# A change to a kernel

A Trainium2 kernel in raw Bass. Each change is traced through the code before it is run; then its result is given, and at the end why.

## The inputs

From the reference program:

~~~python
kernel_name = 'mk_adaln_d1_jaxref_r4_f7cf9a'
~~~

The reference program's inputs, by name, type and shape:

~~~text
L0_attn_x: float32 [4, 1024, 512]
L0_attn_ln1_g: float32 [512]
L0_attn_ln1_b: float32 [512]
L0_attn_ln2_g: float32 [512]
L0_attn_ln2_b: float32 [512]
L0_attn_tm_w: float32 [512]
L0_attn_tm_u: float32 [512]
L0_attn_tm_mu_r: float32 [512]
L0_attn_tm_mu_k: float32 [512]
L0_attn_tm_mu_v: float32 [512]
L0_attn_tm_Wr: float32 [512, 512]
L0_attn_tm_Wk: float32 [512, 512]
L0_attn_tm_Wv: float32 [512, 512]
L0_attn_tm_Wout: float32 [512, 512]
L0_attn_cm_mu_r: float32 [512]
L0_attn_cm_mu_k: float32 [512]
L0_attn_cm_Wr: float32 [512, 512]
L0_attn_cm_Wk: float32 [512, 512]
L0_attn_cm_Wv: float32 [512, 512]
L0_ffn_Wr: float32 [8, 512]
L0_ffn_Wg: float32 [8, 352, 512]
L0_ffn_Wu: float32 [8, 352, 512]
L0_ffn_Wd: float32 [8, 512, 352]
L0_ffn_Wsg: float32 [704, 512]
L0_ffn_Wsu: float32 [704, 512]
L0_ffn_Wsd: float32 [512, 704]
L0_c: float32 [4, 512]
L0_wmod: float32 [512, 3072]
~~~

## The kernel

This version passes the check below. Parts that the changes do not touch are left out, as marked.

~~~python
import math
from contextlib import ExitStack
import concourse.bass as bass
from concourse import mybir
ALU = mybir.AluOpType
ACT = mybir.ActivationFunctionType
AX = mybir.AxisListType
F32 = mybir.dt.float32
F32R = mybir.dt.float32r
I32 = mybir.dt.int32
P = 128
D = 512
C = D // P
B, T = 4, 1024
N = B * T
NT = N // P
TPB = T // P
EPS = 1e-5
E = 8
# ... lines 20 to 27 left out
NJ = NPAIR + NSINGLE
FU = 15
SPLIT = 19
# ... lines 31 to 36 left out
XS_ROWS = E * REGION + SPARE
GROUPS = [(0, 8), (8, 8), (16, 8), (24, 4), (28, 4)]
GT = max(size for _, size in GROUPS)
# ... lines 40 to 46 left out
        self.sem = sem
        self.at = {name: i + 1 for i, name in enumerate(names)}
    def done(self, n, name):
        return self.sem, n * len(self.at) + self.at[name]
# ... lines 51 to 53 left out
    def done(self, n, name):
        return self.sem_of[name], n + 1
class Tile:
    def __init__(self, pair, offset, count, first=0):
        self.pair, self.offset, self.count, self.first = pair, offset, count, first
# ... lines 59 to 75 left out
assert sum(is_single(j) for j in range(NJ)) == NSINGLE and not is_single(NJ - 1)
EARLY0 = 2 * FU
ROUTED0 = 2 * SPLIT
# ... lines 79 to 168 left out
    done = -lead
# ... lines 170 to 173 left out
        done = max(done, CHANNEL_UP_TO[n])
# ... lines 175 to 212 left out
def build(nc, io, out):
# ... lines 214 to 217 left out
    mod_d = scratch("mod_rows", [B, 6 * D])
# ... lines 219 to 223 left out
    xs_d = scratch("expert_in_rows", [XS_ROWS, D])
    ys_d = scratch("expert_out_rows", [NU * P, D])
    ctx = ExitStack()
    with ctx:
        def sem(name):
            return ctx.enter_context(nc.semaphore(name))
        def pair_of_sems(name):
            return [sem(f"{name}{p}") for p in range(2)]
        def steps(name, *names):
            return Steps(sem(name), *names)
        def flat(ap):
            return ap.rearrange("p a b -> p (a b)")
# ... lines 236 to 243 left out
        row_of_tile = tables.put("row_of_tile", [P, NJ], I32)
# ... lines 245 to 257 left out
        single_from = after_vecs.put("single_from", [P, 1, E])
# ... lines 259 to 277 left out
        first = w1_shelf
# ... lines 279 to 312 left out
        second = Shelf(nc, w1_at)
# ... lines 314 to 332 left out
        second.at = max(second.at, w1_at + 8 * 4 * C * D + 4 * (2 * D + D + 8 * D))
# ... lines 334 to 354 left out
        assert second.at <= route_at
        routing = Shelf(nc, route_at)
        slots = routing.put("slots", [P, 2, NT], I32)
        w1 = routing.put("w1", [P, NT, 1])
        w2 = routing.put("w2", [P, NT, 1])
        route = {name: routing.put("route_" + name, [P, GT, E]) for name in ("iota", "ex", "sc", "oh1", "oh2")}
        slot_f = Shelf(nc, routing.at - 2 * 4 * GT * E).put("slot_f", [P, 2 * NT, 1])
        out_slots = Shelf(nc, routing.at - 4 * GT * E).put("out_slots", [P, 2, NT], I32)
        assert GT * E == 2 * NT
# ... lines 364 to 367 left out
        region = routing.put("region", [P, 1, E])
# ... lines 369 to 371 left out
        assert routing.at <= kept_at
# ... lines 373 to 377 left out
        assert made.at <= sc_at + 4 * 2 * D
# ... lines 379 to 386 left out
        mod3 = third.put("mod3", [P, B, D])
        y_rows = third.put("y_rows", [P, 2, D])
        assert third.at <= w1_at
# ... lines 390 to 392 left out
        assert fourth.at <= route_at
        temp = Shelf(nc, w2_at + 4 * RAW)
        count = {name: temp.put("count_" + name, [P, 1, E]) for name in ("total", "padded", "even", "paired", "single", "pair_end", "single_end")}
# ... lines 396 to 404 left out
        row_f = temp.put("row_f", [P, NJ, 1])
        assert temp.at <= w2_at + 4 * (2 * RAW - D)
# ... lines 407 to 419 left out
        mod_t_in = pair_of_sems("mod_t_in")
        gb_in = sem("gb_in")
        x_in = pair_of_sems("x_in")
        h_out = pair_of_sems("h_out")
        hin_in = pair_of_sems("hin_in")
        x2_out = pair_of_sems("x2_out")
        x2_in = pair_of_sems("x2_in")
        x2r_in = pair_of_sems("x2r_in")
        xr_in = pair_of_sems("xr_in")
        xres_out = pair_of_sems("xres_out")
        h3_out = pair_of_sems("h3_out")
# ... lines 431 to 434 left out
        rs_out = sem("rs_out")
        fb_in = pair_of_sems("fb_in")
        zero_out = sem("zero_out")
        raw_gu_in = pair_of_sems("raw_gu_in")
        raw_dn_in = pair_of_sems("raw_dn_in")
        mod3_in = sem("mod3_in")
        sx_in = pair_of_sems("sx_in")
        sr_in = pair_of_sems("sr_in")
        sc_in = pair_of_sems("sc_in")
        sc_out = pair_of_sems("sc_out")
        sc_last_in = pair_of_sems("sc_last_in")
        sc_last_out = sem("sc_last_out")
        pad_out = sem("pad_out")
        tail_out = sem("tail_out")
        ex_in = pair_of_sems("ex_in")
        ys_out = pair_of_sems("ys_out")
        y1_in = pair_of_sems("y1_in")
        y2_in = pair_of_sems("y2_in")
        final_out = pair_of_sems("final_out")
# ... lines 454 to 490 left out
        tk_pe = steps("tk_pe", "turned", "cv")
# ... lines 492 to 508 left out
        pads_zero = sem("pads_zero")
        dn_pad = sem("dn_pad")
        raw_pad = sem("raw_pad")
        hid_pad = sem("hid_pad")
        route_vec = sem("route_vec")
        route_exp = sem("route_exp")
        route_pe = sem("route_pe")
        route_done = sem("route_done")
# ... lines 517 to 560 left out
        def mod_t_ready(t):
            batch = t.n // TPB
# ... lines 563 to 565 left out
                eng.wait_ge(h_out[p], 16 * (NT // 2))
        MOD_AT = [1, 2, 7, 8, 9, 14]
        MOD_DONE = MOD_AT[-1]
# ... lines 569 to 574 stand in the diff
        def load_raw_gu(sp, i, gu_rows):
            sp.dma_start(raw[i][:, 0:C * GU], gu_rows).then_inc(raw_gu_in[i], 16)
        def load_raw_dn(sp, i, dn_rows):
# ... lines 578 to 582 left out
        def wait_a2(eng):
            eng.wait_ge(*lg_vec.done(NT - 1, "copied"))
            for p in range(2):
                eng.wait_ge(xres_out[p], 16 * (NT // 2))
                eng.wait_ge(h3_out[p], 16 * (NT // 2))
# ... lines 588 to 593 left out
        def _(sp):
# ... lines 595 to 604 left out
            def store_mod(m):
                sp.wait_ge(mod_vec, MOD_AT[m])
                sp.dma_start(mod_d[:, m * D:(m + 1) * D], mod_rows[m]).then_inc(mod_out, 16)
# ... lines 608 to 620 left out
            for b in range(B):
                sp.dma_start(flat(mod1[:, b]), mod_d[b, 0:2 * D].partition_broadcast(P)).then_inc(mod1_in, 16)
# ... lines 623 to 628 left out
            sp.dma_start(u_bc[:], io["u"].partition_broadcast(P)).then_inc(u_in, 16)
# ... lines 630 to 635 left out
            def load_x(t):
                if t.pair is None and t.n < 3:
                    return
                row = sp.snap(t.n * P) if t.pair is not None else t.n * P
                if t.back(2).real():
                    sp.wait_ge(*lnh_vec.done(t.back(2).n, "scaled"))
                sp.dma_start(x_t[:, t.p, :], x_d[bass.ds(row, P), :]).then_inc(x_in[t.p], 16)
            def store_h(t):
                row = sp.snap(t.n * P) if t.pair is not None else t.n * P
                sp.wait_ge(*lnh_vec.done(t.n, "h"))
                sp.dma_start(h_d[bass.ds(row, P), :], h_t[:, t.p, :]).then_inc(h_out[t.p], 16)
            def spare_rows(t):
                if t.only(1):
                    for first in range(E * REGION, XS_ROWS, P):
                        sp.dma_start(xs_d[first:first + P, :], zero_rows[:]).then_inc(zero_out, 16)
            sp.wait_ge(zeroed, 1)
            def load_hin(t):
                row = sp.snap(t.n * P) if t.pair is not None else t.n * P
# ... lines 654 to 656 left out
                sp.dma_start(hin_t[:, t.p, :], h_d[bass.ds(row, P), :]).then_inc(hin_in[t.p], 16)
            def store_x2(t):
                row = sp.snap(t.n * P) if t.pair is not None else t.n * P
                sp.wait_ge(*x2_vec.done(t.n, "x2"))
                sp.dma_start(x2_d[bass.ds(row, P), :], hin_t[:, t.p, :]).then_inc(x2_out[t.p], 16)
            def load_x2(t):
                row = sp.snap(t.n * P) if t.pair is not None else t.n * P
# ... lines 664 to 666 left out
                sp.dma_start(x2_t[:, t.p, :], x2_d[bass.ds(row, P), :]).then_inc(x2_in[t.p], 16)
# ... lines 668 to 672 left out
            def load_shared_gu(i):
                sp.dma_start(flat(gu_in[i][:]), io["sh_gu"][i]).then_inc(sw_in[i], 16)
# ... lines 675 to 688 left out
            def load_gb(batch):
                sp.dma_start(gb_t[:], mod_d[batch, 5 * D:6 * D].partition_broadcast(P)).then_inc(gb_in, 16)
            def load_shared(t):
# ... lines 692 to 696 left out
                if t.pair is None and t.n == 2 * TPB + LAG + 1:
                    sp.wait_ge(*base_vec.done(TPB - 1, "gated"))
                    load_gb(1)
            def later_x2(t):
                if t.pair is not None or t.n >= 2:
                    load_x2(t)
            def load_mod(t):
                if t.n % TPB:
                    return
                batch = t.n // TPB
                if batch >= 2:
                    sp.wait_ge(*ln3_vec.done((batch - 1) * TPB - 1, "h3"))
                sp.dma_start(mod_t[:, batch % 2].rearrange("p a d -> p (a d)"),
                             mod_d[batch, 2 * D:5 * D].partition_broadcast(P)).then_inc(mod_t_in[batch % 2], 16)
# ... lines 711 to 737 left out
            def store_rs(v):
                if not 0 < v.n < 2 * FU or v.p:
# ... lines 740 to 744 left out
            def load_scattered(n):
                if n == 0:
                    sp.wait_ge(route_ones, 2)
                    sp.wait_ge(route_const, 4)
                if n >= 2:
                    sp.wait_ge(sc_out[n % 2], 32 * (n // 2))
                sp.wait_ge(h3_out[n % 2], 16 * (n // 2) + 16)
                sp.dma_start(sc_rows[:, n % 2, :], h3_d[n * P:(n + 1) * P, :]).then_inc(sc_in[n % 2], 16)
            def load_next_scattered(t):
                for n in scattered_at(t.n + 1):
                    load_scattered(n)
# ... lines 756 to 763 left out
            def time_step_and_gate_up(t):
                shared_gate_up(t)
                time_step(t)
# ... lines 767 to 780 stand in the diff
                    sp.wait_ge(sr_in[order % 2], 16 * (order // 2))
                sp.dma_start(base[:, n, :], xres_d[n * P:(n + 1) * P, :]).then_inc(sr_in[order % 2], 16)
            expert_of = {}
            def load_gu(j):
# ... lines 785 to 791 left out
                load_raw_gu(sp, j % 2, io["ex_gu"][bass.ds(expert_of[j], 1)].rearrange("a p c -> (a p) c"))
            def load_dn(j):
                if j >= 2:
                    sp.wait_ge(*rw_lo_vec.done(j - 2, "dn_lo"))
                if j >= NJ:
                    load_raw_dn(sp, j % 2, io["sh_dn"][j - NJ])
# ... lines 798 to 820 stand in the diff
                j, half = UNIT[ROUTED0 + k].load, UNIT[ROUTED0 + k].half
                column = table_column(j)
                first = sp.value_load(row_of_tile[0:1, column:column + 1], min_val=0,
                                      max_val=XS_ROWS - (P if is_single(j) else R))
                if k >= 2:
                    sp.wait_ge(*x_pe.done(k - 2, "turned"))
                sp.dma_start(ex_x[:, k % 2, :], xs_d[bass.ds(first + half * P, P), :]).then_inc(ex_in[k % 2], 16)
            sp.wait_ge(h3T_out, 16 * NT)
            sp.wait_ge(pad_out, 16 * E)
            for p in range(2):
                sp.wait_ge(sc_out[p], 32 * 13)
            sp.wait_ge(sc_last_out, 32 * (NT - 26))
            for k in range(3):
                load_rows(k)
            sp.wait_ge(rs_out, 16 * FU)
            def load_base(n):
# ... lines 837 to 839 left out
            def routed_step(unit):
                if unit.k + 3 < NU:
                    load_rows(unit.k + 3)
                if unit.begins and unit.load < FU:
                    load_base(unit.load)
                elif unit.begins and SPLIT <= unit.load < NT:
                    load_residual(unit.load)
                for j, part in LO_BEFORE[unit.u] + LO_AFTER[unit.u]:
                    if j + 2 < NJ + 2:
# ... lines 849 to 854 stand in the diff
                sp.wait_ge(*cb_vec.done(q, "out"))
                sp.dma_start(out_d[2 * q * P:2 * (q + 1) * P, :].rearrange("(a p) d -> p a d", p=P),
                             cb_out[:, q % 2]).then_inc(final_out[q % 2], 16)
# ... lines 858 to 864 left out
        def _(pool):
            pool.memset(ident[:], 0.0).then_inc(const_pool, 1)
            pool.iota(keep_i[:].rearrange("p (t c) -> p t c", c=C), [[0, NT // TPB], [1, TPB], [0, C]], base=0,
# ... lines 868 to 919 left out
            def scatter(n):
                pool.wait_ge(route_vec, (group_of(n) + 1) * ROUTE_OPS)
                pool.wait_ge(sc_in[n % 2], 16 * (n // 2) + 16)
                for k in range(2):
                    pool.indirect_dma_start(xs_d, bass.IndirectOffsetOnAxis(ap=slots[:, k, n:n + 1], axis=0),
# ... lines 925 to 928 left out
            def route_consts(t):
# ... lines 930 to 937 left out
                pool.tensor_copy(region[:, 0, :], region_i[:]).then_inc(route_const, 1)
# ... lines 939 to 965 left out
            pool.memset(y_rows[:, 0, :], 0.0).then_inc(pads_zero, 1)
# ... lines 967 to 972 left out
            def scatter_last(n):
                pool.wait_ge(route_vec, (group_of(n) + 1) * ROUTE_OPS)
# ... lines 975 to 985 left out
            for pair in range(NT // 2):
                for k, (rows, arrived) in enumerate(((cb_y1, y1_in), (cb_y2, y2_in))):
                    if pair >= 2:
                        pool.wait_ge(*(cb_vec.done(pair - 2, "both") if k else cb_act.done(pair - 2, "first")))
                    for a in range(2):
                        n = 2 * pair + a
                        pool.indirect_dma_start(rows[:, pair % 2, a, :], None, ys_d,
                                                bass.IndirectOffsetOnAxis(ap=out_slots[:, k, n:n + 1], axis=0)
                                                ).then_inc(arrived[pair % 2], 16)
        @block.scalar
        def _(act):
            act.wait_ge(c_in, 16)
            act.activation(cT[:], cT[:], ACT.Silu).then_inc(silu_c, 1)
            for i, w in enumerate(ORDER):
# ... lines 1000 to 1002 left out
                act.activation(flat(hi[w][:]), staged[i], ACT.Copy).then_inc(wsplit_hi, 1)
# ... lines 1004 to 1027 left out
            def rwhi(t):
# ... lines 1029 to 1031 left out
                act.activation(flat(rw_hi[:]), PS_TR[:], ACT.Copy).then_inc(rw_act.sem, 1)
# ... lines 1033 to 1053 left out
            def k2_of(t):
                if t.back(1).real():
                    act.wait_ge(*tk_pe.done(t.back(1).n, "turned"))
# ... lines 1057 to 1060 left out
            def k2hi(t):
                if t.back(1).real():
                    act.wait_ge(*tk_pe.done(t.back(1).n, "cv"))
                act.wait_ge(*tk_pe.done(t.n, "turned"))
                act.activation(flat(k2_hi[:]), PS_TK[:], ACT.Copy).then_inc(tk_act.sem, 1)
            def h3hi(t):
# ... lines 1067 to 1070 left out
                act.activation(flat(h3_hl[:, 0]), PS_T23[:], ACT.Copy).then_inc(t3_act.sem, 1)
# ... lines 1072 to 1076 left out
            def shared_hi(t):
                if t.only(0) or t.only(2):
                    i = t.n // 2
                    act.wait_ge(sw_in[i], 16)
                    act.activation(flat(gu_hi[i][:]), flat(gu_in[i][:]), ACT.Copy).then_inc(sh_split_hi, 1)
                if t.pair is None and 3 <= t.n <= 4:
# ... lines 1083 to 1085 left out
                    act.activation(flat(dn_hi[i][:]), flat(dn_in[i][:]), ACT.Copy).then_inc(sh_split_hi, 1)
            def hidhi(u, follows=True):
# ... lines 1088 to 1090 left out
                act.activation(flat(hid_hi[:]), PS_H[:, 0:FK * P], ACT.Copy).then_inc(u_act.sem, 1)
# ... lines 1092 to 1103 left out
            def first_turned(t):
                if t.pair is None and t.n == LAG - 1:
# ... lines 1106 to 1110 left out
            def silu_of(v):
# ... lines 1112 to 1117 left out
                if v.n == 2 * FU - 1:
                    load_turned(FU + 1)
                else:
                    fused_turned(v.half + 1)
                if v.n == 2 * FU - 3:
                    act.wait_ge(*xh2_vec.done(NT - 1, "xhat"))
                    load_turned(FU)
# ... lines 1125 to 1129 left out
            def route_exp_of(g):
                if g is not None:
                    ex = route["ex"][:, 0:GROUPS[g][1], :]
                    act.wait_ge(route_vec, g * ROUTE_OPS + ROUTE_LESS_MAX)
                    act.activation(ex, ex, ACT.Exp).then_inc(route_exp, 1)
# ... lines 1135 to 1154 left out
            def routed_x_hi(k):
                if k >= 2:
                    act.wait_ge(*u_pe.done(ROUTED0 + k - 2, "up"))
                else:
                    act.wait_ge(*u_pe.done(max(u for u in UNIT if UNIT[u].early and UNIT[u].x_slot == k), "up"))
                act.wait_ge(*x_pe.done(k, "turned"))
                act.activation(flat(ex_x_hi[k % 2]), PS_X[:], ACT.Copy).then_inc(x_act.sem, 1)
            def expert_hi(j, part):
                if part == "gu":
                    act.wait_ge(*u_pe.done(LAST_OF[j - 2], "up"))
                    act.wait_ge(raw_gu_in[j % 2], 16 * (j // 2) + 16)
                    act.activation(flat(gu_hi[j % 2][:]), raw[j % 2][:, 0:C * GU], ACT.Copy).then_inc(rw_hi_act.sem, 1)
                else:
                    act.wait_ge(*u_pe.done(LAST_OF[j - 2], "down"))
                    act.wait_ge(raw_dn_in[j % 2], 32 * (j // 2) + 32)
                    act.activation(flat(dn_hi[j % 2][:]), raw[j % 2][:, C * GU:RAW], ACT.Copy).then_inc(rw_hi_act.sem, 1)
            def store_y(k):
                j, half = UNIT[ROUTED0 + k].load, UNIT[ROUTED0 + k].half
                column = table_column(j)
                first = NPAIR * R + (column - NPAIR) * P if is_single(j) else column * R + half * P
                act.wait_ge(*y_row_vec.done(k, "y"))
                act.dma_start(ys_d[first:first + P, :], y_rows[:, k % 2, :]).then_inc(ys_out[k % 2], 16)
# ... lines 1177 to 1189 stand in the diff
                unit = UNIT[u]
                for piece in HI_FIRST[u]:
                    expert_hi(*piece)
                if unit.k + 1 < NU:
                    routed_x_hi(unit.k + 1)
# ... lines 1195 to 1198 left out
                if unit.k >= NU - 2:
                    act.wait_ge(*u_pe.done(u, "up"))
                    load_turned(SPLIT + unit.k - (NU - 2))
                if unit.k >= 2:
                    store_y(unit.k - 2)
            def first_product(q):
# ... lines 1205 to 1207 left out
                elif q >= 2:
# ... lines 1209 to 1233 left out
        def _(dve):
            def split_lo(i):
                w = ORDER[i]
                dve.wait_ge(wsplit_hi, i + 1)
                dve.tensor_tensor(flat(lo[w][:]), staged[i], flat(hi[w][:]).bitcast(F32),
                                  ALU.subtract).then_inc(wsplit_lo, 1)
            def mod_row(m):
                dve.wait_ge(mod_mm, m + 1)
                step = MOD_AT[m - 1] if m else 0
                if m in (GA, GB):
                    dve.wait_ge(mod_vec, step)
                    dve.tensor_scalar(gate_sign, psum[m][0:B, :], 0.0, 2.0, ALU.is_ge, ALU.mult).then_inc(mod_vec, 1)
                    dve.tensor_scalar(gate_neg, psum[m][0:B, :], -1.0, 0.25, ALU.mult, ALU.max).then_inc(mod_vec, 1)
                    dve.wait_ge(mod_vec, step + 2)
                    dve.tensor_scalar(gate_sign, gate_sign, -1.0, None, ALU.add).then_inc(mod_vec, 1)
                    dve.tensor_tensor(gate_neg, psum[m][0:B, :], gate_neg, ALU.max).then_inc(mod_vec, 1)
                    dve.wait_ge(mod_vec, step + 4)
                    dve.tensor_tensor(mod_rows[m], gate_sign, gate_neg, ALU.mult).then_inc(mod_vec, 1)
                else:
                    dve.tensor_scalar(mod_rows[m], psum[m][0:B, :], 1.0 if m in (CA, CB) else 0.0, None,
# ... lines 1254 to 1267 left out
            dve.wait_ge(mod1_in, 16 * B)
            def split_staged(t):
                if t.pair is None and t.n == 0:
# ... lines 1271 to 1273 left out
            def split_last(t):
                if t.pair is None and t.n == 0:
# ... lines 1276 to 1288 left out
            def scaled(t):
                batch = t.n // TPB
                dve.wait_ge(*lnx_vec.done(t.n, "moments"))
                dve.scalar_tensor_tensor(xh[:], x_t[:, t.p, :], mv1[:, t.p, 0:1],
                                         mod1[:, bass.ds(batch, 1), 1, :].rearrange("p a d -> p (a d)"), ALU.subtract,
                                         ALU.mult).then_inc(lnh_vec.sem, 1)
            def h_of(t):
                batch = t.n // TPB
                if t.back(2).real():
                    dve.wait_ge(h_out[t.p], 16 * t.half)
                elif t.n == 0:
# ... lines 1300 to 1302 left out
                dve.scalar_tensor_tensor(h_t[:, t.p, :], xh[:], rstd1[:, t.p, :],
                                         mod1[:, bass.ds(batch, 1), 0, :].rearrange("p a d -> p (a d)"), ALU.mult,
# ... lines 1305 to 1317 left out
            def first_col(t):
                if t.back(1).real():
                    dve.wait_ge(*h1T_act.done(t.back(1).n, "h1T"))
                dve.tensor_tensor(h1T[:, t.p, :, 0:1], h1T[:, 1 - t.p, :, P:P + 1],
                                  keep[:, bass.ds(t.n * C, C)].unsqueeze(2), ALU.mult).then_inc(mix_vec.sem, 1)
# ... lines 1323 to 1372 left out
            def first_col_2(t):
                if t.back(1).real():
                    dve.wait_ge(*h2T_act.done(t.back(1).n, "h2T"))
                dve.tensor_tensor(h2T[:, t.p, :, 0:1], h2T[:, 1 - t.p, :, P:P + 1],
                                  keep[:, bass.ds(t.n * C, C)].unsqueeze(2), ALU.mult).then_inc(mix2_vec.sem, 1)
# ... lines 1378 to 1396 left out
            def y_of(t):
                dve.wait_ge(*tk_pe.done(t.n, "cv"))
# ... lines 1399 to 1404 left out
            def gated(t):
                dve.wait_ge(*mod_t_ready(t))
                dve.wait_ge(*res_vec.done(t.n, "x3"))
                dve.tensor_tensor(sr2[:, t.p, :], sr2[:, t.p, :], mod_t[:, t.n // TPB % 2, 0, :], ALU.mult).then_inc(res_vec.sem, 1)
# ... lines 1409 to 1477 left out
            def base_fused(tile, last_unit, follows):
                dve.wait_ge(*u_pe.done(last_unit, "down"))
                dve.wait_ge(gb_in, 16 * (tile // TPB) + 16)
# ... lines 1481 to 1489 left out
            taken = [0]
            def link(instruction):
                taken[0] += 1
                instruction.then_inc(route_vec, 1)
                dve.wait_ge(route_vec, taken[0])
            def less_max(g):
                n0, size = GROUPS[g]
                mx, ex = row["mx"][:, 0:size, :], route["ex"][:, 0:size, :]
                dve.wait_ge(*lg_vec.done(n0 + size - 1, "copied"))
                link(dve.tensor_reduce(mx[:, :, 0], logits[:, n0:n0 + size, :], AX.X, ALU.max))
                link(dve.tensor_tensor(ex, logits[:, n0:n0 + size, :], mx.to_broadcast([P, size, E]), ALU.subtract))
                assert taken[0] == g * ROUTE_OPS + ROUTE_LESS_MAX
            def best(size, w, one_hot):
                scores, tmp, iota = route["sc"][:, 0:size, :], route["ex"][:, 0:size, :], route["iota"][:, 0:size, :]
# ... lines 1504 to 1509 left out
            def softmax_and_first(g):
                n0, size = GROUPS[g]
                ex, total, rec = route["ex"][:, 0:size, :], row["sum"][:, 0:size, :], row["rec"][:, 0:size, :]
                dve.wait_ge(route_exp, g + 1)
                link(dve.tensor_reduce(total[:, :, 0], ex, AX.X, ALU.add))
                link(dve.reciprocal(rec, total))
                link(dve.tensor_tensor(route["sc"][:, 0:size, :], ex, rec.to_broadcast([P, size, E]), ALU.mult))
                dve.wait_ge(route_const, 4)
                best(size, w1[:, n0:n0 + size, :], route["oh1"][:, 0:size, :])
            def second(g):
                n0, size = GROUPS[g]
                scores, oh1, oh2 = (flat(route[name][:, 0:size, :]) for name in ("sc", "oh1", "oh2"))
                link(dve.scalar_tensor_tensor(scores, oh1, -2.0, scores, ALU.mult, ALU.add))
                best(size, w2[:, n0:n0 + size, :], route["oh2"][:, 0:size, :])
                link(dve.tensor_tensor(flat(hot[:, GT - size:GT, :]), oh1, oh2, ALU.add))
                assert taken[0] == g * ROUTE_OPS + ROUTE_HOT
            def row_slots(g):
                n0, size = GROUPS[g]
                pos, tmp, sums = route["sc"][:, 0:size, :], route["ex"][:, 0:size, :], row["s1"][:, 0:size, :]
# ... lines 1529 to 1531 left out
                assert taken[0] == g * ROUTE_OPS + ROUTE_RANK
                for k, name in enumerate(("oh1", "oh2")):
                    link(dve.tensor_tensor(tmp, route[name][:, 0:size, :], pos, ALU.mult))
                    link(dve.tensor_reduce(sums[:, :, 0], tmp, AX.X, ALU.add))
                    link(dve.tensor_copy(slots[:, k, n0:n0 + size], sums[:, :, 0]))
                assert taken[0] == (g + 1) * ROUTE_OPS
# ... lines 1538 to 1561 left out
            steady = [(logits_out, 3), (routing(3, row_slots), None), (routing(0, less_max), None),
                      (first_col_2, -1), (x3, 1), (gated, 1), (xres, 1), (mixes_2, -1), (fused_hidlo, LAG), (mix_lo_2, -1),
                      (stats_3, 1), (moments_3, 1), (xhat_2, -2), (fused_hid, LAG), (k2lo, 0), (h3lo, 2),
                      (routing(1, softmax_and_first), None), (routing(2, second), None),
# ... lines 1566 to 1581 left out
            for i in range(2):
                dve.memset(raw[i][F % P:P, RAW - D:RAW], 0.0).then_inc(raw_pad, 1)
# ... lines 1584 to 1586 left out
            def expert_tables():
                total, padded, even, paired = (count[name] for name in ("total", "padded", "even", "paired"))
                pair_end = count["pair_end"]
                iota = route["iota"][:, 0:1, :]
                link(dve.tensor_tensor(upto[:], iota.to_broadcast([P, E, E]),
# ... lines 1592 to 1597 stand in the diff
                link(dve.tensor_scalar(even_i[:], count_i[:], -R, None, ALU.bitwise_and))
                link(dve.tensor_copy(even[:, 0, :], even_i[:]))
                running(even, pair_end)
                link(dve.tensor_scalar(pair_end[:], pair_end[:], float(NPAIR * R), None, ALU.min))
# ... lines 1602 to 1608 stand in the diff
                running(single, single_end)
                link(dve.tensor_scalar(step_single[:], padded[:], -1.0, float(REGION), ALU.mult, ALU.add))
                link(dve.tensor_tensor(step_single[:, :, 0:E - 1], step_single[:, :, 0:E - 1], paired[:, :, 1:E], ALU.add))
                link(dve.tensor_scalar(step_single[:, :, E - 1:E], step_single[:, :, E - 1:E], float(SPARE_PAIRS * R), None,
                                       ALU.add))
                dve.wait_ge(table_const, 1)
                for ends, steps_of, p0, p1 in ((pair_end, step_pair, 0, NPAIR), (single_end, step_single, NPAIR, NJ)):
                    here = [P, p1 - p0, E]
# ... lines 1617 to 1622 stand in the diff
                link(dve.tensor_reduce(row_f[:, :, 0], steps_below[:], AX.X, ALU.add))
# ... lines 1624 to 1629 stand in the diff
                link(dve.tensor_tensor(single_from[:], region[:], paired[:], ALU.add))
                link(dve.tensor_scalar(begin_single[:], begin_single[:], float(NPAIR * R), None, ALU.add))
                link(dve.tensor_tensor(begin_single[:], begin_single[:], pair_end[:], ALU.subtract))
                link(dve.tensor_tensor(begin_pair[:, :, 1:E], single_end[:, :, 0:E - 1], padded[:, :, 0:E - 1], ALU.subtract))
# ... lines 1634 to 1654 stand in the diff
            def hid_of(u):
                dve.wait_ge(*u_pe.done(u - 2, "turned"))
# ... lines 1657 to 1662 stand in the diff
                dve.tensor_tensor(gated_t[:], PS_Y[:], mod3[:, n // TPB, :], ALU.mult).then_inc(base_vec.sem, 1)
                order = n - FU
                dve.wait_ge(sr_in[order % 2], 16 * (order // 2) + 16)
                if n >= 2 * COMBINED_FIRST:
# ... lines 1667 to 1669 left out
            def x_lo(k):
                dve.wait_ge(*x_act.done(k, "hi"))
                dve.tensor_tensor(flat(ex_x_lo[k % 2]), PS_X[:], flat(ex_x_hi[k % 2]).bitcast(F32),
                                  ALU.subtract).then_inc(x_vec.sem, 1)
            def expert_lo(j, part):
# ... lines 1675 to 1677 left out
                dve.tensor_tensor(flat(w_lo[j % 2][:]), raw[j % 2][:, cols], flat(w_hi[j % 2][:]).bitcast(F32),
                                  ALU.subtract).then_inc(rw_lo_vec.sem, 1)
            def y_of_unit(k):
                if k >= 2:
                    dve.wait_ge(ys_out[k % 2], 16 * (k // 2))
                dve.wait_ge(*u_pe.done(ROUTED0 + k, "down"))
                dve.tensor_copy(y_rows[:, k % 2, :], PS_Y[:]).then_inc(y_row_vec.sem, 1)
# ... lines 1685 to 1701 stand in the diff
                if unit.k + 1 < NU:
                    x_lo(unit.k + 1)
                hidlo_rows(u - 1)
# ... lines 1705 to 1711 left out
                else:
                    base_of(SPLIT - 1)
            def weighted(q):
# ... lines 1715 to 1722 left out
                batch = q // (TPB // 2)
                dve.tensor_tensor(cb_out[:, p], cb_out[:, p], mod3[:, batch:batch + 1, :].to_broadcast([P, 2, D]),
                                  ALU.mult).then_inc(cb_vec.sem, 1)
            def combined(q):
# ... lines 1727 to 1729 left out
                if q >= COMBINED_FIRST:
                    for n in range(2 * q, 2 * q + 2):
                        order = n - FU
# ... lines 1733 to 1737 left out
            for u in range(LATE0, UNITS):
                unit = UNIT[u]
                pairs = [q for q in range(NT // 2) if combined_at(q) == (unit.n, unit.half)]
                if unit.n == SPLIT + 1 and not unit.half:
                    for k in range(2):
                        dve.wait_ge(fb_in[k], 16 * len(range(k, FU, 2)))
# ... lines 1744 to 1764 left out
        def _(pe):
            pe.wait_ge(silu_c, 1)
            for m in range(6):
                if m % 2 == 0:
                    pe.wait_ge(wmod_in[m // 2], 16 * C)
                for c in range(C):
                    last = pe.matmul(psum[m][0:B, :], cT[:, c, :], wmod[:, c, m * D:(m + 1) * D], start=(c == 0),
# ... lines 1772 to 1783 left out
            def r(t):
                if t.back(1).real():
                    pe.wait_ge(*sr_act.done(t.back(1).n, "sr"))
                if t.pair is None and t.n == 0:
# ... lines 1788 to 1835 left out
            def tk(t):
# ... lines 1837 to 1839 left out
                turn(pe, PS_TK, k2_t).then_inc(tk_pe.sem, 1)
            def cv(t):
# ... lines 1842 to 1846 left out
                product(pe, cv_bank(t.n)[:], chunks_of(k2_hi), chunks_of(k2_lo), chunks_of(hi["v2"]),
                        chunks_of(lo["v2"])).then_inc(tk_pe.sem, 1)
# ... lines 1849 to 1880 left out
            def fused_up(v):
# ... lines 1882 to 1896 left out
                if g is not None:
                    pe.wait_ge(route_vec, g * ROUTE_OPS + ROUTE_RANK)
# ... lines 1899 to 1911 left out
            def rank(g):
                n0, size = GROUPS[g]
                first = GT - size
                pe.wait_ge(route_ones, 2)
                pe.wait_ge(route_vec, g * ROUTE_OPS + ROUTE_HOT)
# ... lines 1917 to 1937 left out
            ramp = [(later_r2, 0), (tk, 1), (later_k2, 0), (t3, 2), (cv, 1), (router, 2), (t2, -2)]
            middle = [(r2, 0), (tk, 1), (k2, 0), (cv, 1), (fused_up, LAG), (tk, 0), (t3, 2), (cv, 0), (router, 2), (t2, -2)]
            steady = [(r2, 0), (k2, 0), (fused_up, LAG), (tk, 0), (t3, 2), (fused_down, LAG), (cv, 0),
                      (rank_in_step, None), (router, 2), (t2, -2)]
            channel_step = by_phase(before, ramp, middle, steady)
            def time_step_with_first(t):
# ... lines 1944 to 1947 left out
                elif t.only(NT + 1):
# ... lines 1949 to 1954 left out
            def up(u):
# ... lines 1956 to 1960 left out
                elif not unit.half:
# ... lines 1962 to 1964 left out
                if u == EARLY0:
                    pe.wait_ge(*lg_vec.done(NT - 1, "copied"))
                    pe.wait_ge(*u_vec.done(2 * FU - 1, "hid"))
                elif u == EARLY0 + 1:
                    pe.wait_ge(*t3_vec.done(NT - 1, "h3_lo"))
                    pe.wait_ge(*y_vec.done(NT - 1, "y"))
                else:
                    pe.wait_ge(*u_vec.done(u - 2, "hid"))
                    if u == EARLY0 + 2:
                        pe.wait_ge(route_vec, (len(GROUPS) - 1) * ROUTE_OPS + ROUTE_RANK)
# ... lines 1975 to 1983 left out
            def down(u):
                unit = UNIT[u]
                if unit.routed:
                    if unit.k:
                        pe.wait_ge(*y_row_vec.done(unit.k - 1, "y"))
                    else:
                        pe.wait_ge(*base_vec.done(SPLIT - 1, "gated"))
                    if unit.begins:
                        pe.wait_ge(*rw_lo_vec.done(unit.load, "dn_lo"))
                elif not unit.half:
# ... lines 1994 to 2001 left out
            def turn_rows(k):
                if k:
                    pe.wait_ge(*x_vec.done(k - 1, "lo"))
                pe.wait_ge(ex_in[k % 2], 16 * (k // 2) + 16)
                turn(pe, PS_X, ex_x[:, k % 2, :]).then_inc(x_pe.sem, 1)
# ... lines 2007 to 2012 stand in the diff
                    fused_last_down(u - 1)
                    continue
                if u == EARLY0 + 1:
# ... lines 2016 to 2023 stand in the diff
    import numpy as np
    import concourse.bacc as bacc
# ... lines 2026 to 2047 left out
    out = nc.dram_tensor("out", (B, T, D), F32, kind="ExternalOutput").ap()
# ... lines 2049 to 2051 left out
~~~

## The check

Each version is built for the chip and then run in the instruction-level simulator with its race detector on. The run must end, and the outputs must be finite and agree with the reference within bounds. A version can fail by a data race, a semaphore race, a deadlock, NaN or inf, wrong values, a read of memory that it has not written, or a refusal by the build. The simulator fills memory that was never written with NaN and refuses most reads of bytes that still belong to an earlier tile.

## Change 1, to the kernel above

~~~diff
--- before.py
+++ after.py
@@ -569,6 +569,9 @@
         CONSTS = 5
         ROUTE_OPS = 25
         ROUTE_LESS_MAX, ROUTE_HOT, ROUTE_RANK = 2, 17, 19
+        EARLY_BATCHES = range(FU // TPB, (SPLIT - 1) // TPB + 1)
+        PAD_ROWS_AT = len(GROUPS) * ROUTE_OPS + 3
+        SHIFTS_AT = PAD_ROWS_AT + 35
         def bridge(dve, which, reached):
             dve.wait_ge(*reached)
             dve.tensor_copy(bridge_col[:, which:which + 1], eps[:])
@@ -767,14 +770,11 @@
             joined(lead, time_lag, time_step_and_gate_up, channel_step_and_rows)
             def load_last_scattered(n):
                 sp.dma_start(last_rows(n), h3_d[n * P:(n + 1) * P, :]).then_inc(sc_last_in[n // 30], 16)
-            wait_a2(sp)
-            for n in range(24, 26):
-                load_scattered(n)
-            for n in range(26, 30):
-                load_last_scattered(n)
-            sp.wait_ge(raw_pad, 2)
-            for b in range(B):
+            sp.wait_ge(*tk_pe.done(NT - 1, "cv"))
+            def load_mod3(b):
                 sp.dma_start(mod3[:, b, :], mod_d[b, 5 * D:6 * D].partition_broadcast(P)).then_inc(mod3_in, 16)
+            for b in EARLY_BATCHES:
+                load_mod3(b)
             def load_residual(n):
                 order = n - FU
                 if order >= 2:
@@ -798,23 +798,35 @@
                 else:
                     load_raw_dn(sp, j % 2, io["ex_dn"][bass.ds(expert_of[j], 1)].rearrange("a f d -> (a f) d"))
             def pad_rows(e):
+                if e >= 2:
+                    sp.wait_ge(pad_out, 16 * (e - 1))
                 first = sp.value_load(pad_row[0:1, e:e + 1], min_val=e * REGION, max_val=e * REGION + N)
                 sp.dma_start(xs_d[bass.ds(first, P), :], y_rows[:, 0, :]).then_inc(pad_out, 16)
+            wait_a2(sp)
+            for n in range(24, 26):
+                load_scattered(n)
+            for n in range(26, 30):
+                load_last_scattered(n)
             for n in range(FU, FU + 2):
                 load_residual(n)
             sp.wait_ge(*base_vec.done(FU - 1, "base"))
             sp.dma_start(xres_d[(FU - 1) * P:FU * P, :], rs_t[:]).then_inc(rs_out, 16)
-            for n in range(FU + 2, SPLIT):
-                load_residual(n)
+            sp.wait_ge(pads_zero, 1)
+            sp.wait_ge(route_vec, PAD_ROWS_AT)
+            for e in range(E // 2):
+                pad_rows(e)
             for n in range(30, NT):
                 sp.wait_ge(sc_out[n % 2], 32 * 13)
                 load_last_scattered(n)
+            for e in range(E // 2, E):
+                pad_rows(e)
+            sp.wait_ge(raw_pad, 2)
             sp.wait_ge(route_done, 1)
             load_gu(0)
             load_dn(0)
-            sp.wait_ge(pads_zero, 1)
-            for e in range(E):
-                pad_rows(e)
+            for n in range(FU + 2, SPLIT):
+                load_residual(n)
+            sp.wait_ge(route_vec, SHIFTS_AT)
             load_gu(1)
             load_dn(1)
             def load_rows(k):
@@ -849,6 +861,9 @@
                         (load_gu if part == "gu" else load_dn)(j + 2)
             load_gu(2)
             load_dn(2)
+            for b in range(B):
+                if b not in EARLY_BATCHES:
+                    load_mod3(b)
             for u in range(ROUTED0, LATE0):
                 routed_step(UNIT[u])
             for q in range(COMBINED_FIRST):
@@ -1177,13 +1192,14 @@
             for u in range(EARLY0, ROUTED0):
                 unit = UNIT[u]
                 hidhi(u - 1)
+                if u == ROUTED0 - 1:
+                    routed_x_hi(0)
                 for piece in HI_FIRST[u]:
                     expert_hi(*piece)
                 silu(u, unit.slot)
                 if unit.half and unit.n + 2 < SPLIT:
                     act.wait_ge(*u_pe.done(u, "up"))
                     load_turned(unit.n + 2)
-            routed_x_hi(0)
             act.wait_ge(h3T_out, 16 * NT)
             expert_hi(0, "dn")
             for u in range(ROUTED0, LATE0):
@@ -1592,6 +1608,7 @@
                                        route["iota"][:, 0, :].unsqueeze(2).to_broadcast([P, E, E]), ALU.is_le))
                 link(dve.tensor_tensor(total[:], carry[:], region[:], ALU.subtract))
                 link(dve.tensor_copy(pad_row[:], carry[:, 0, :]))
+                assert taken[0] == PAD_ROWS_AT
                 link(dve.tensor_scalar(count_i[:], total[:, 0, :], float(P - 1), None, ALU.add))
                 link(dve.tensor_scalar(count_i[:], count_i[:], -P, None, ALU.bitwise_and))
                 link(dve.tensor_copy(padded[:, 0, :], count_i[:]))
@@ -1602,7 +1619,7 @@
                 link(dve.tensor_copy(paired[:], pair_end[:]))
                 link(dve.tensor_tensor(paired[:, :, 1:E], pair_end[:, :, 1:E], pair_end[:, :, 0:E - 1], ALU.subtract))
                 link(dve.tensor_scalar(step_pair[:], paired[:], -1.0, float(REGION), ALU.mult, ALU.add))
-            def tile_tables():
+            def tile_ends():
                 padded, paired, single = (count[name] for name in ("padded", "paired", "single"))
                 pair_end, single_end = count["pair_end"], count["single_end"]
                 link(dve.tensor_tensor(single[:], padded[:], paired[:], ALU.subtract))
@@ -1617,6 +1634,8 @@
                     link(dve.tensor_tensor(below[:, p0:p1, :], ends[:].to_broadcast(here), first_row[:, p0:p1, :], ALU.is_le))
                     link(dve.tensor_tensor(steps_below[:, p0:p1, :], below[:, p0:p1, :], steps_of[:].to_broadcast(here),
                                            ALU.mult))
+            def tile_tables():
+                paired = count["paired"]
                 link(dve.tensor_reduce(eid_f[:, :, 0], below[:], AX.X, ALU.add))
                 link(dve.tensor_scalar(eid_f[:], eid_f[:], float(E - 1), None, ALU.min))
                 link(dve.tensor_copy(eid[:], eid_f[:, :, 0]))
@@ -1624,6 +1643,10 @@
                 link(dve.tensor_tensor(row_f[:, :, 0], row_f[:, :, 0], first_row[:, :, 0], ALU.add))
                 link(dve.tensor_tensor(row_f[:, NPAIR:NJ, :], row_f[:, NPAIR:NJ, :],
                                        paired[:, :, 0:1].to_broadcast([P, NSINGLE, 1]), ALU.add))
+                dve.tensor_copy(row_of_tile[:], row_f[:, :, 0]).then_inc(route_done, 1)
+            def slot_shifts():
+                padded, paired, single = (count[name] for name in ("padded", "paired", "single"))
+                pair_end, single_end = count["pair_end"], count["single_end"]
                 begin_pair, begin_single = shift["pair"], shift["single"]
                 link(dve.tensor_tensor(begin_pair[:], pair_end[:], paired[:], ALU.subtract))
                 link(dve.tensor_tensor(begin_single[:], single_end[:], single[:], ALU.subtract))
@@ -1634,21 +1657,26 @@
                 link(dve.tensor_scalar(begin_pair[:, :, 1:E], begin_pair[:, :, 1:E], -1.0, -float(NPAIR * R + REGION),
                                        ALU.mult, ALU.add))
                 link(dve.tensor_tensor(begin_pair[:, :, 1:E], begin_pair[:, :, 1:E], pair_end[:, :, 0:E - 1], ALU.add))
-                dve.tensor_copy(row_of_tile[:], row_f[:, :, 0]).then_inc(route_done, 1)
-            def result_slots():
+                assert taken[0] == SHIFTS_AT, taken[0]
+            every = [P, 2 * NT, E]
+            def slots_past(which):
                 past = y_rows[:, 1, :].rearrange("p (n e) -> p n e", e=E)
-                every = [P, 2 * NT, E]
-                link(dve.tensor_copy(slot_f[:, :, 0], flat(slots[:])))
-                for froms, name, added in ((region, "pair", "sc"), (single_from, "single", "ex")):
+                if which == 0:
+                    link(dve.tensor_copy(slot_f[:, :, 0], flat(slots[:])))
+                for froms, name, added in (((region, "pair", "sc"), (single_from, "single", "ex"))[which],):
                     link(dve.tensor_tensor(past, slot_f[:].to_broadcast(every), froms[:].to_broadcast(every), ALU.is_ge))
                     link(dve.tensor_tensor(past, past, shift[name][:].to_broadcast(every), ALU.mult))
                     link(dve.tensor_reduce(flat(route[added][:]), past, AX.X, ALU.add))
+            def first_slots():
+                slots_past(0)
+            def result_slots():
+                slots_past(1)
                 for added in ("sc", "ex"):
                     link(dve.tensor_tensor(slot_f[:, :, 0], slot_f[:, :, 0], flat(route[added][:]), ALU.add))
                 dve.tensor_copy(flat(out_slots[:]), slot_f[:, :, 0]).then_inc(slots_done, 1)
             LAST = len(GROUPS) - 1
-            BEFORE_HID = {0: (softmax_and_first, second), 2: (expert_tables,), 3: (result_slots,)}
-            AFTER_HID = {1: (row_slots,), 2: (tile_tables,)}
+            BEFORE_HID = {0: (softmax_and_first, second), 2: (expert_tables,), 3: (tile_tables,), 4: (first_slots,)}
+            BEHIND_HID = {1: (row_slots,), 2: (tile_ends,), 3: (slot_shifts,), 4: (result_slots,)}
             def pieces(table, u):
                 for piece in table.get(u - EARLY0, ()):
                     piece(*([LAST] if piece in (softmax_and_first, second, row_slots) else []))
@@ -1657,6 +1685,8 @@
                 hid_rows(u, UNIT[u].slot, UNIT[u].slot)
             def base_of(n):
                 if n == FU:
+                    dve.wait_ge(mod3_in, 16 * len(EARLY_BATCHES))
+                elif n == SPLIT:
                     dve.wait_ge(mod3_in, 16 * B)
                 dve.wait_ge(*u_pe.done(2 * n + 1 + (0 if n < SPLIT else NU), "down"))
                 dve.wait_ge(*base_vec.done(n - 1, "base"))
@@ -1685,17 +1715,18 @@
             for u in range(EARLY0, ROUTED0):
                 unit = UNIT[u]
                 hidlo_rows(u - 1)
+                if u == ROUTED0 - 1:
+                    x_lo(0)
                 pieces(BEFORE_HID, u)
                 for piece in LO_BEFORE[u]:
                     expert_lo(*piece)
                 hid_of(u)
+                pieces(BEHIND_HID, u)
                 if not unit.half:
                     if unit.n == FU:
                         base_fused(FU - 1, 2 * FU - 1, True)
                     else:
                         base_of(unit.n - 1)
-                pieces(AFTER_HID, u)
-            x_lo(0)
             expert_lo(0, "dn")
             for u in range(ROUTED0, LATE0):
                 unit = UNIT[u]
@@ -2007,6 +2038,8 @@
             for u in range(EARLY0, UNITS):
                 if ROUTED0 <= u < LATE0 - 1:
                     turn_rows(u + 1 - ROUTED0)
+                elif u == ROUTED0 - 1:
+                    turn_rows(0)
                 turn_hid(u - 1)
                 up(u)
                 if u == EARLY0:
@@ -2016,8 +2049,6 @@
                     pe.wait_ge(*u_vec.done(EARLY0, "hid"))
                     rank(len(GROUPS) - 1)
                 down(u - 1)
-                if u == ROUTED0 - 1:
-                    turn_rows(0)
             turn_hid(UNITS - 1)
             down(UNITS - 1)
 def kernel(**inputs):
~~~

### Trace

1. Hunks in order.
 - Constants: EARLY_BATCHES, PAD_ROWS_AT, SHIFTS_AT.
 - SP: `wait_a2`, loads 24..29 and the `raw_pad` wait move down; a `tk_pe` "cv" wait and an early load of two mod3 batches (`mod3_in`) go in.
 - SP: `pad_rows` gains a wait on `pad_out`; pads split around loads 30 and 31; new waits on `route_vec`; residuals 17, 18 go later.
 - SP: the other mod3 batches load after `load_dn(2)`.
 - ACT: `routed_x_hi(0)` moves into u = ROUTED0-1.
 - DVE: tables are split into tile_ends, tile_tables, slot_shifts, first_slots, result_slots; two asserts; `mod3_in` waits split; x_lo(0) earlier.
 - PE: turn_rows(0) before turn_hid and up of ROUTED0-1.

2. Numbers. FU=15, SPLIT=19, TPB=8, so EARLY_BATCHES = range(1, 3) = 1, 2. EARLY0=30, ROUTED0=38. PAD_ROWS_AT = 5*25+3 = 128, SHIFTS_AT = 163. expert_tables links upto, total, pad_row: 125+3 = 128, so the first assert holds, given that row_slots asserted 125 at the end of group 4.

3. Does the second assert hold? After pad_row: count_i, count_i, padded (3), even_i, even (2), `running` (R), min (1), paired, paired, step_pair (3) make 9+R. tile_ends: single, R, three step_single, four in the loop: 8+R. tile_tables: eid_f twice, eid, row_f three times: 6; the `row_of_tile` copy increments `route_done`, not `route_vec`. slot_shifts: two begins, single_from, two on begin_single, three on begin_pair: 8. The sum is 31+2R, which is 35 for R=2. The body of `running` is left out; a product and a reduce give two, which agrees. Nothing printed contradicts it.

4. Table order on DVE. u=32: expert_tables, hid, tile_ends. u=33: tile_tables, hid, slot_shifts. u=34: first_slots, hid, result_slots. tile_tables reads `below`, `row_f` and `paired`, written in u=32 and linked. slot_shifts reads `pair_end`, `single_end`, `single`, `padded`, all written earlier. slots_past(0) makes slot_f, "pair" into sc; slots_past(1) makes "single" into ex; result_slots then adds both. The arithmetic matches the old loop. `every` is defined in the enclosing scope before any call.

5. Can raw[1] land on live counters? `temp` starts at w2_at + 4*RAW. slot_shifts still reads there after `route_done`. The line `sp.wait_ge(route_vec, SHIFTS_AT)` stands before `load_gu(1)`, and link 163 is the last of slot_shifts. Closed by that wait. slots_past reads `shift`, also after this point; in the old order those reads also came after `route_done`, which released load_gu(1), and that version ran clean, so the placement of `shift` is not newly exposed. raw[0] still waits on `raw_pad` 2 and `route_done`.

6. mod3. Early, batches 1 and 2 give `mod3_in` 32. base_of(15) waits 32 and reads batch 1; 16..18 read 2. Could the later two DMAs meet that 32? They are issued after load_dn(2), which waits `rw_lo_vec.done(0, "dn_lo")`; DVE runs expert_lo(0,"dn") after the early loop, hence after base_of(15). Ordered. base_of(19) waits 64, all four. Whether the first `weighted` of batch 0 comes behind it lies in left-out lines. What mod3 overlays before "cv" of the last tile is in lines left out also.

7. Cycle search. SP waits `route_vec` 128, met by DVE in u=32 before base_of(15). DVE needs residual 15 and 16 for base_of(15), base_of(16); both are issued before that wait. Residual 17 is needed at u=36; before it SP needs `route_done` (u=33). SP's loads 30, 31 and the pads behind them need Pool's scatters 0 to 25, released by 100. turn_rows(0) at u=37 needs `ex_in`, whose load_rows(0) comes after 163 (u=33) and the pad and scatter totals, none of which needs u=37. ACT's routed_x_hi(0) waits an early "up" and x_pe; PE's up(37) printed wait is hid of 35. No cycle in the printed lines.

8. pad_rows: `if e >= 2: sp.wait_ge(pad_out, 16 * (e - 1))`, then a DMA with `.then_inc(pad_out, 16)`. Run it: e=0 and e=1 issue with no wait, two DMAs in flight on one semaphore. e=2 waits 16. Up to 32 increments can be outstanding, so 16 can come from DMA 0 alone, DMA 1 alone, or a mixture of both. e=3 waits 32 with DMAs 0, 1, 2 issued (48); e=7 waits 96 with 112 issued.

9. Is there an order between those DMAs that closes this? Both go out on SP. The Trainium skill's page "DMA: Bandwidth & Descriptors" says that a DMA's 16 increments come from engines that finish independently, that completion is not FIFO per issuing engine, and that two DMAs in flight sharing one semaphore can let a wait pass before the earlier has landed. Between e=0 and e=1 stand only a value_load and no wait on `pad_out`. For e=3 and e=4 the loads of 30 and 31 sit between with `sc_out` waits, which say nothing of `pad_out`.

10. Does the rest of the kernel treat this as ordered? load_residual uses `sr_in[order % 2]` and waits `16 * (order // 2)` before issuing on the same semaphore, so each of those waits is for everything issued on it. raw_gu_in, ys_out, sc_out are pairs likewise, and `mod1_in` is waited at its full 16*B. The old pad_out was waited only at 16*E, the total. The new wait is the first printed one below the issued total. No data depends on it: rows go to distinct regions and load_rows still waits 16*E, so values would be right; the wait itself is ambiguous.

11. y_rows[:, 0]: `pads_zero` 1 precedes the first pad; y_of_unit(0) follows "down" of unit 38, behind ex_in, behind pad_out 128. Closed.

12. Weighing. The ambiguous wait at e=2 exists on every schedule, since two increments from different DMAs are always unordered there. Deadlock, data order and counts close on printed lines; the mod3 overlay remains unseen. The race detector should object to the wait on `pad_out` first, at the third pad row.

Verdict before the run: it fails with a semaphore race (chance of passing: 27 in 100).

### Result

The version failed with a semaphore race.

~~~text
SemaphoreRace: SP (I-1088) waits for semaphore $159 pad_out >= 16, which can be met by SP (I-1071) (incremented it to 16) and also by SP (I-1085) (incremented it to 32): on hardware the wait may pass after either.
~~~

## Trying a fix

Steps 8 and 9 found it: the wait `pad_out >= 16` of SP I-1088 is that of `e = 2`; I-1071 and I-1085 are pads 0 and 1. Each wait must count everything issued: `16 * e`. That also cures pads 3 to 7 and leaves other users of `pad_out` alone.

~~~diff
--- before.py
+++ after.py
@@ -800,5 +800,5 @@
             def pad_rows(e):
                 if e >= 2:
-                    sp.wait_ge(pad_out, 16 * (e - 1))
+                    sp.wait_ge(pad_out, 16 * e)
                 first = sp.value_load(pad_row[0:1, e:e + 1], min_val=e * REGION, max_val=e * REGION + N)
                 sp.dma_start(xs_d[bass.ds(first, P), :], y_rows[:, 0, :]).then_inc(pad_out, 16)
~~~

Pad 2 now waits for 32, the sum of pads 0 and 1, and pad 7 for 112, the sum of seven; every later increment is issued after the wait, so none is ambiguous. SP only waits for its own issued DMAs, so no cycle arises, and the final 128 is unchanged. The fault may have hidden another: likely the first `weighted` against the late `mod3` loads, or the place of `mod3` and the new table order. Chance of passing: 72 in 100.

The patched version passed the check.

The pass confirms that waiting for all issued increments cures the fault; the patched version was not run on a chip. It adds more order than needed: pads 0 and 1 still overlap, but from `e = 2` each pad waits for all earlier ones, so the pacing of two in flight is given up. "Each wait must count everything issued" is too strong: a smaller count is safe where each uncounted increment is ordered after the wait, or after the increments that the wait counts. The check raised nothing on the guessed `mod3` risk.

## Why change 1 failed

The deciding rule comes from the message: a wait must not be one that different, unordered increments can meet. The DMA page of the Trainium skill supports it. Before the change the only printed wait on `pad_out` was the total, `16 * E`, which no single pad could meet.

By the printed code a chip would not be harmed (not run): the pads' shared source is only read, and the new wait guards no buffer.

The trace in hindsight. The forecast was right. Step 8 decided it by running e=0, 1, 2, and step 9 showed that nothing orders the first two DMAs against each other. Step 10 rightly added that no data depends on the wait, but one sentence of it goes too far: the new wait is not the first printed one below the issued total. DVE's `sr_in` wait for 16 in `base_of(16)` can stand after SP has issued the residual of tile 18 on the same semaphore. That wait is ordered, because `load_residual` itself waits for the earlier 16 before it issues. What sets the `pad_out` wait apart is that no such wait orders its first two DMAs.

Step 3 took R=2 for the left-out body of `running`; the total 31+2R recounts correctly. Step 4 is wrong to count `row_f` among what u=32 wrote: `tile_tables` itself writes `row_f` first, from `steps_below`, and it is `steps_below` that u=32 wrote and linked. The order that the step concludes still holds. Step 6 left the `mod3` overlay and `weighted` to unseen lines. The patched version left `mod3` as the change had it and passed, so the check found no fault there, though the printed lines alone do not show why.

To carry over. When a change adds a pacing wait on a semaphore shared by several DMAs, compare each wait value with the total that can be issued on it before the wait passes; a smaller value can be ambiguous unless the increments that it leaves out are ordered after those that it counts.
